# A change to a kernel

A Trainium2 kernel in raw Bass. Each change is traced through the code before it is run; then its result is given, and at the end why.

## The inputs

From the reference program:

~~~python
kernel_name = 'mk_seq_preln_d1_jaxref_r8_2db59b'
_drawn_inputs = setup_inputs
def setup_inputs(seed: int=0):
    np.random.seed(seed)
    _w = jnp.asarray
    def _L0_attn_setup():
        import jax, jax.numpy as jnp
        import numpy as np
        EMBED_DIM = 128
        key = jax.random.key(seed)
        ks = jax.random.split(key, 9)
        B, S, D = (4, 512, EMBED_DIM)
        s = 1.0 / np.sqrt(D)
        inp = {'x': jax.random.normal(ks[0], (B, S, D), dtype=jnp.float32)}
        names = ['q', 'k', 'v', 'out']
        for i, n in enumerate(names):
            inp[f'w_{n}'] = jax.random.uniform(ks[1 + 2 * i], (D, D), jnp.float32, -s, s)
            inp[f'b_{n}'] = jax.random.uniform(ks[2 + 2 * i], (D,), jnp.float32, -s, s)
        return inp
    _L0_attn_in = _L0_attn_setup()
    def _L0_ffn_setup():
        import jax, jax.numpy as jnp
        import numpy as np
        B, S, H, I, E = (2, 512, 128, 64, 8)
        key = jax.random.key(seed)
        ks = jax.random.split(key, 5)
        scale_h = 1.0 / np.sqrt(H)
        scale_i = 1.0 / np.sqrt(I)
        return {'hidden_states': jax.random.normal(ks[0], (B, S, H), dtype=jnp.float32), 'gate_w': jax.random.normal(ks[1], (E, H), dtype=jnp.float32) * scale_h, 'w_gate': jax.random.normal(ks[2], (E, I, H), dtype=jnp.float32) * scale_h, 'w_up': jax.random.normal(ks[3], (E, I, H), dtype=jnp.float32) * scale_h, 'w_down': jax.random.normal(ks[4], (E, H, I), dtype=jnp.float32) * scale_i}
    _L0_ffn_in = _L0_ffn_setup()
    _d = {'L0_attn_x': _L0_attn_in['x'], 'L0_attn_w_q': _L0_attn_in['w_q'], 'L0_attn_b_q': _L0_attn_in['b_q'], 'L0_attn_w_k': _L0_attn_in['w_k'], 'L0_attn_b_k': _L0_attn_in['b_k'], 'L0_attn_w_v': _L0_attn_in['w_v'], 'L0_attn_b_v': _L0_attn_in['b_v'], 'L0_attn_w_out': _L0_attn_in['w_out'], 'L0_attn_b_out': _L0_attn_in['b_out'], 'L0_ffn_gate_w': _L0_ffn_in['gate_w'], 'L0_ffn_w_gate': _L0_ffn_in['w_gate'], 'L0_ffn_w_up': _L0_ffn_in['w_up'], 'L0_ffn_w_down': _L0_ffn_in['w_down']}
    _x0 = _d['L0_attn_x']
    _d['L0_attn_x'] = jax.random.normal(jax.random.fold_in(jax.random.key(seed), 1), (8, 256, 128), dtype=_x0.dtype)
    del _x0
    return _d
def setup_inputs(seed=0):
    import zlib
    import numpy as np
    out = dict(_drawn_inputs(seed))
    spreads = {}
    factors = {'L0_attn_b_q': 4.869, 'L0_attn_b_k': 8.0}
    for name, (base, spread) in spreads.items():
        noise = np.random.default_rng([zlib.crc32(name.encode()), seed]).standard_normal(out[name].shape)
        drawn = base * np.exp(spread * noise) if base else spread * noise
        out[name] = jnp.asarray(drawn.astype(out[name].dtype))
    for name, factor in factors.items():
        out[name] = (out[name] * factor).astype(out[name].dtype)
    return out
~~~

## The kernel

This version passes the check below.

~~~python
from contextlib import ExitStack
import concourse.bass as bass
from concourse import mybir
F32 = mybir.dt.float32
F32R = mybir.dt.float32r
BF16 = mybir.dt.bfloat16
ALU = mybir.AluOpType
ACT = mybir.ActivationFunctionType
AX_X = mybir.AxisListType.X
P = 128
D = 128
BATCHES, SEQ = 8, 256
EXPERTS, HIDDEN = 8, 64
BT = SEQ // P
TILES = BATCHES * BT
CHUNKS = EXPERTS * HIDDEN // P
PER_CHUNK = P // HIDDEN
SCALE = float(D) ** -0.5
EPS = 1e-5
PENALTY = -1e30
LOOPED = 3
AHEAD = 2 * BT
PAIRS = (BATCHES - LOOPED) // 2
WQ, WK, WV, WOT, BQ, BK, BV = 0, D, 2 * D, 3 * D, 4 * D, 4 * D + 1, 4 * D + 2
ATTN_COLS = 4 * D + 3
def layer_kernel(nc, x, attn_w, bo, gate_up_t, down_t, router_t, out):
    with ExitStack() as ctx:
        def sb(name, shape, dt=F32):
            return ctx.enter_context(nc.sbuf_tensor(name, shape, dt))
        def bank(name):
            return ctx.enter_context(nc.psum_tensor(name, [P, 512], F32))
        def sem(name):
            return ctx.enter_context(nc.semaphore(name))
        x_all = sb("x_all", [P, TILES, D])
        x_bias = sb("x_bias", [P, TILES, D])
        x_mid = sb("x_mid", [P, TILES, D])
        y_all = sb("y_all", [P, TILES, D])
        attn_sb = sb("attn_sb", [P, ATTN_COLS])
        bo_row = sb("bo_row", [1, D])
        gate_up = sb("gate_up", [P, 2, CHUNKS, P])
        gate_up_hi = sb("gate_up_hi", [P, 2, CHUNKS, P], F32R)
        gate_up_lo = sb("gate_up_lo", [P, 2, CHUNKS, P], F32R)
        down_w = sb("down_w", [P, CHUNKS, D])
        router_w = sb("router_w", [P, EXPERTS])
        ident = sb("ident", [P, P])
        ones = sb("ones", [P, P])
        bv_wide = sb("bv_wide", [P, P])
        bq_wide = sb("bq_wide", [P, P])
        prefer = sb("prefer", [P, BT, EXPERTS])
        penalty = sb("penalty", [EXPERTS, CHUNKS, PER_CHUNK, HIDDEN], BF16)
        scratch = sb("scratch", [1, 1])
        eps = sb("eps", [P, TILES])
        half_neg = sb("half_neg", [P, TILES])
        m_sb = sb("m_sb", [P, D])
        q_bias = sb("q_bias", [P, 1])
        vo_sb = sb("vo_sb", [P, D + 1])
        out_bias = sb("out_bias", [P, D])
        qk_bias = sb("qk_bias", [P, 1])
        stats1 = sb("stats1", [P, TILES, 6])
        mv1 = sb("mv1", [P, TILES, 2])
        rstd1 = sb("rstd1", [P, TILES])
        shift1 = sb("shift1", [P, TILES])
        xn = sb("xn", [P, 2, BT, D])
        xn_t = sb("xn_t", [P, 2, SEQ])
        q_t = sb("q_t", [P, 2, SEQ])
        vo = sb("vo", [P, 2, BT, D + 1])
        shift = sb("shift", [P, 2, BT])
        neg_max = sb("neg_max", [P, 2, BT])
        neg_max_less = sb("neg_max_less", [P, 2, BT])
        exp_bias = sb("exp_bias", [P, 2, BT])
        probs = sb("probs", [P, 2, BT, SEQ])
        row_sum = sb("row_sum", [P, 2, BT])
        row_inv = sb("row_inv", [P, 2, BT])
        probs_t = sb("probs_t", [P, 2, BT, SEQ])
        stats2 = sb("stats2", [P, 2, BT, 6])
        mv2 = sb("mv2", [P, 2, BT, 2])
        var2 = sb("var2", [P, 2, BT])
        rstd2 = sb("rstd2", [P, 2, BT])
        centred = sb("centred", [P, 2, BT, D])
        xm = sb("xm", [P, 2, BT, D])
        xm_t = sb("xm_t", [P, 2, SEQ])
        top = sb("top", [P, 2, BT])
        is_top = sb("is_top", [P, 2, BT, EXPERTS])
        ranked = sb("ranked", [P, 2, BT, EXPERTS])
        first = sb("first", [P, 2, BT])
        unrouted = sb("unrouted", [P, 2, BT, EXPERTS])
        exp_top = sb("exp_top", [P, 2, BT])
        exp_top1 = sb("exp_top1", [P, 2, BT])
        route_w = sb("route_w", [P, 2, BT])
        xs = sb("xs", [P, 2, BT, D])
        xs_hi = sb("xs_hi", [P, 2, SEQ], F32R)
        xs_lo = sb("xs_lo", [P, 2, SEQ], F32R)
        unrouted_t = sb("unrouted_t", [EXPERTS, 2, SEQ], BF16)
        hid_t = sb("hid_t", [P, 2, CHUNKS, SEQ])
        tanh_g = sb("tanh_g", [P, 2, SEQ])
        silu2 = sb("silu2", [P, 2, SEQ])
        turn_bank = bank("turn_bank")
        query_bank = bank("query_bank")
        score_bank = bank("score_bank")
        probs_bank = bank("probs_bank")
        attn_bank = bank("attn_bank")
        even_bank, odd_bank = bank("gate_up_even"), bank("gate_up_odd")
        down_bank = bank("down_bank")
        loop_banks = (even_bank, odd_bank, attn_bank, even_bank)
        wide_banks = (even_bank, odd_bank, score_bank, probs_bank)
        x_first_in, x_rest_in = sem("x_first_in"), sem("x_rest_in")
        attn_in, bo_in, gate_up_in, down_in, router_in = (
            sem("attn_in"), sem("bo_in"), sem("gate_up_in"), sem("down_in"), sem("router_in"))
        out_stored = sem("out_stored")
        filled, wide_set = sem("filled"), sem("wide_set")
        ident_set, penalty_set, prefer_set = sem("ident_set"), sem("penalty_set"), sem("prefer_set")
        m_multiplied, vo_w_multiplied, bias_multiplied = (
            sem("m_multiplied"), sem("vo_w_multiplied"), sem("bias_multiplied"))
        m_ready, vo_w_ready, bias_ready = sem("m_ready"), sem("vo_w_ready"), sem("bias_ready")
        split_hi, split_ready = sem("split_hi"), sem("split_ready")
        stats1_done, mv1_done, var1_done, rstd1_done, shift1_done = (
            sem("stats1_done"), sem("mv1_done"), sem("var1_done"), sem("rstd1_done"), sem("shift1_done"))
        xn_done, xn_turned, xn_t_ready = sem("xn_done"), sem("xn_turned"), sem("xn_t_ready")
        q_multiplied, q_ready = sem("q_multiplied"), sem("q_ready")
        vo_multiplied, vo_ready = sem("vo_multiplied"), sem("vo_ready")
        scored, max_done, less_done, bias_done, exp_done = (
            sem("scored"), sem("max_done"), sem("less_done"), sem("bias_done"), sem("exp_done"))
        shift_done, row_inv_done, x_bias_ready = sem("shift_done"), sem("row_inv_done"), sem("x_bias_ready")
        probs_turned, probs_t_ready = sem("probs_turned"), sem("probs_t_ready")
        attended, x_mid_done = sem("attended"), sem("x_mid_done")
        stats2_done, mv2_done, var2_done, rstd2_done, xm_done = (
            sem("stats2_done"), sem("mv2_done"), sem("var2_done"), sem("rstd2_done"), sem("xm_done"))
        centred_done = sem("centred_done")
        xm_turned, xm_t_ready = sem("xm_turned"), sem("xm_t_ready")
        logits_done, top_done, top_exp_done = sem("logits_done"), sem("top_done"), sem("top_exp_done")
        is_top_done, ranked_done, first_done, unrouted_done = (
            sem("is_top_done"), sem("ranked_done"), sem("first_done"), sem("unrouted_done"))
        exp_top1_done, route_w_done = sem("exp_top1_done"), sem("route_w_done")
        unrouted_turned, unrouted_t_ready = sem("unrouted_turned"), sem("unrouted_t_ready")
        xs_done, xs_turned, xs_hi_ready, xs_lo_ready = (
            sem("xs_done"), sem("xs_turned"), sem("xs_hi_ready"), sem("xs_lo_ready"))
        gate_up_done, tanh_done, silu_done, hid_done = (
            sem("gate_up_done"), sem("tanh_done"), sem("silu_done"), sem("hid_done"))
        down_done, y_done = sem("down_done"), sem("y_done")
        x_dram = x.rearrange("b (h p) d -> p (b h) d", p=P)
        out_dram = out.rearrange("b (h p) d -> p (b h) d", p=P)
        def batch_tiles(buffer, b):
            return buffer[:, bass.ds(b * BT, BT), :]
        def tile_of(buffer, b, t):
            return buffer[:, bass.ds(b * BT + t, 1), :].rearrange("p a d -> p (a d)")
        def cols(t, width=P):
            return slice(t * width, (t + 1) * width)
        block = ctx.enter_context(nc.Block())
        @block.sync
        def _(sp):
            sp.dma_start(x_all[:, 0:AHEAD, :], x_dram[:, 0:AHEAD, :]).then_inc(x_first_in, 16)
            sp.dma_start(x_all[:, AHEAD:TILES, :], x_dram[:, AHEAD:TILES, :]).then_inc(x_rest_in, 16)
            sp.dma_start(down_w[:, :, :], down_t.rearrange("(c p) d -> p c d", p=P)).then_inc(down_in, 16)
            with sp.Fori(0, BATCHES) as h:
                sp.wait_ge(y_done, h + 1)
                sp.dma_start(batch_tiles(out_dram, h), batch_tiles(y_all, h)).then_inc(out_stored, 16)
            sp.wait_ge(out_stored, 16 * BATCHES)
        @block.gpsimd
        def _(pool):
            nc.gpsimd.memset(ident[:, :], 0.0).then_inc(ident_set, 1)
            pool.wait_ge(ident_set, 1)
            nc.gpsimd.affine_select(out=ident[:, :], in_=ident[:, :], compare_op=ALU.not_equal, fill=1.0,
                                    base=0, pattern=[[-1, P]], channel_multiplier=1).then_inc(ident_set, 1)
            def inverse_std1(lo, hi, step):
                pool.wait_ge(mv1_done, hi)
                nc.gpsimd.tensor_tensor(rstd1[:, lo:hi], mv1[:, lo:hi, 1], eps[:, lo:hi], ALU.add
                                        ).then_inc(var1_done, 1)
                pool.wait_ge(var1_done, step)
                nc.gpsimd.tensor_tensor(rstd1[:, lo:hi], rstd1[:, lo:hi], half_neg[:, lo:hi], ALU.pow
                                        ).then_inc(rstd1_done, 1)
            def inverse_std2(j, p):
                pool.wait_ge(mv2_done, j + 1)
                nc.gpsimd.tensor_tensor(var2[:, p, :], mv2[:, p, :, 1], eps[:, 0:BT], ALU.add
                                        ).then_inc(var2_done, 1)
                pool.wait_ge(var2_done, j + 1)
                nc.gpsimd.tensor_tensor(rstd2[:, p, :], var2[:, p, :], half_neg[:, 0:BT], ALU.pow
                                        ).then_inc(rstd2_done, 1)
            def normalise2(j, p):
                def spread(v):
                    return v.rearrange("p (t a) -> p t a", a=1).broadcast_to([P, BT, D])
                nc.gpsimd.tensor_tensor(centred[:, p, :, :], batch_tiles(x_mid, j), spread(mv2[:, p, :, 0]),
                                        ALU.subtract).then_inc(centred_done, 1)
                pool.wait_ge(centred_done, j + 1)
                nc.gpsimd.tensor_tensor(xm[:, p, :, :], centred[:, p, :, :], spread(rstd2[:, p, :]),
                                        ALU.mult).then_inc(xm_done, 1)
            def add_bias(i):
                bias = out_bias[:, :].rearrange("p (a d) -> p a d", a=1).broadcast_to([P, BT, D])
                nc.gpsimd.tensor_tensor(batch_tiles(x_bias, i), batch_tiles(x_all, i), bias, ALU.add
                                        ).then_inc(x_bias_ready, 1)
            pool.wait_ge(filled, 3)
            inverse_std1(0, AHEAD, 1)
            nc.gpsimd.memset(penalty[:, :, :, :], 0.0).then_inc(penalty_set, 1)
            pool.wait_ge(penalty_set, 1)
            nc.gpsimd.affine_select(out=penalty[:, :, :, :], in_=penalty[:, :, :, :], compare_op=ALU.not_equal,
                                    fill=PENALTY, base=0,
                                    pattern=[[-PER_CHUNK, CHUNKS], [-1, PER_CHUNK], [0, HIDDEN]],
                                    channel_multiplier=1).then_inc(penalty_set, 1)
            nc.gpsimd.iota(prefer[:, :, :], pattern=[[0, BT], [-1, EXPERTS]], base=EXPERTS,
                           channel_multiplier=0, allow_small_or_imprecise_dtypes=True).then_inc(prefer_set, 1)
            inverse_std1(AHEAD, LOOPED * BT, 2)
            inverse_std1(LOOPED * BT, TILES, 3)
            pool.wait_ge(x_rest_in, 16)
            pool.wait_ge(bias_ready, 1)
            for b in range(LOOPED):
                add_bias(b)
            pool.wait_ge(split_hi, 1)
            nc.gpsimd.tensor_tensor(gate_up_lo[:, :, :, :], gate_up[:, :, :, :],
                                    gate_up_hi[:, :, :, :].bitcast(F32), ALU.subtract).then_inc(split_ready, 1)
            for b in range(LOOPED):
                inverse_std2(b, b % 2)
                normalise2(b, b % 2)
            with pool.Fori(0, PAIRS) as pair:
                for p in range(2):
                    add_bias(pair * 2 + (LOOPED + p))
                    inverse_std2(pair * 2 + (LOOPED + p), 1 - p)
                    normalise2(pair * 2 + (LOOPED + p), 1 - p)
            add_bias(BATCHES - 1)
            inverse_std2(BATCHES - 1, 1)
            normalise2(BATCHES - 1, 1)
        @block.scalar
        def _(act):
            act.dma_start(attn_sb[:, :], attn_w).then_inc(attn_in, 16)
            act.dma_start(bo_row[:, :], bo).then_inc(bo_in, 16)
            act.dma_start(gate_up[:, :, :, :], gate_up_t.rearrange("d (a c p) -> d a c p", a=2, p=P)
                          ).then_inc(gate_up_in, 16)
            act.dma_start(router_w[:, :], router_t).then_inc(router_in, 16)
            nc.scalar.preload_act_table(ACT.Exp)
            def keep_vo_product():
                product = odd_bank
                act.wait_ge(vo_w_multiplied, 1)
                nc.scalar.activation(vo_sb[:, 0:D], product[:, 0:D], ACT.Copy)
                nc.scalar.activation(vo_sb[:, D:D + 1], product[:, D:D + 1], ACT.Copy, scale=SCALE
                                     ).then_inc(vo_w_ready, 1)
            def keep_biases():
                products = even_bank
                act.wait_ge(bias_multiplied, 1)
                nc.scalar.activation(qk_bias[:, :], products[:, D:D + 1], ACT.Copy, scale=SCALE)
                nc.scalar.activation(out_bias[:, :], products[:, 0:D], ACT.Copy).then_inc(bias_ready, 1)
            def normalise1(i, p):
                for t in range(BT):
                    tile = bass.ds(i * BT + t, 1)
                    last = nc.scalar.activation(xn[:, p, t, :], tile_of(x_all, i, t), ACT.Identity,
                                                scale=rstd1[:, tile], bias=shift1[:, tile])
                last.then_inc(xn_done, 1)
            def keep_xn(i, p, source=turn_bank):
                act.wait_ge(xn_turned, i + 1)
                nc.scalar.activation(xn_t[:, p, :], source[:, 0:SEQ], ACT.Copy).then_inc(xn_t_ready, 1)
            def keep_q(i, p, source=query_bank):
                act.wait_ge(q_multiplied, i + 1)
                nc.scalar.activation(q_t[:, p, :], source[:, 0:SEQ], ACT.Identity, scale=SCALE,
                                     bias=q_bias[:, 0:1]).then_inc(q_ready, 1)
            def keep_vo(i, p, source=probs_bank):
                act.wait_ge(vo_multiplied, i + 1)
                nc.scalar.activation(vo[:, p, :, :],
                                     source[:, 0:BT * (D + 1)].rearrange("p (t n) -> p t n", t=BT),
                                     ACT.Copy).then_inc(vo_ready, 1)
            def exponents(i, p, source=score_bank, tiles=range(BT)):
                act.wait_ge(bias_done, i + 1)
                for t in tiles:
                    last = nc.scalar.activation(probs[:, p, t, :], source[:, cols(t, SEQ)], ACT.Exp,
                                                bias=exp_bias[:, p, t:t + 1], accum_out=row_sum[:, p, t:t + 1])
                if t == BT - 1:
                    last.then_inc(exp_done, 1)
            def keep_probs(i, p, source=probs_bank):
                act.wait_ge(probs_turned, i + 1)
                nc.scalar.activation(probs_t[:, p, :, :], source[:, :].rearrange("p (j i) -> p j i", j=BT),
                                     ACT.Copy).then_inc(probs_t_ready, 1)
            def keep_xm(j, p):
                act.wait_ge(xm_turned, j + 1)
                nc.scalar.activation(xm_t[:, p, :], turn_bank[:, 0:SEQ], ACT.Copy).then_inc(xm_t_ready, 1)
            def exp_of_top(j, p):
                act.wait_ge(top_done, j + 1)
                nc.scalar.activation(exp_top[:, p, :], top[:, p, :], ACT.Exp, scale=-1.0).then_inc(top_exp_done, 1)
            def weigh_xm(j, p):
                act.wait_ge(route_w_done, j + 1)
                for t in range(BT):
                    last = nc.scalar.activation(xs[:, p, t, :], xm[:, p, t, :], ACT.Copy,
                                                scale=route_w[:, p, t:t + 1])
                last.then_inc(xs_done, 1)
            def keep_unrouted(j, p):
                act.wait_ge(unrouted_turned, j + 1)
                nc.scalar.activation(unrouted_t[:, p, :], query_bank[0:EXPERTS, 0:SEQ], ACT.Copy
                                     ).then_inc(unrouted_t_ready, 1)
            def round_xs(j, p):
                act.wait_ge(xs_turned, j + 1)
                nc.scalar.activation(xs_hi[:, p, :], turn_bank[:, 0:SEQ], ACT.Copy).then_inc(xs_hi_ready, 1)
            def tanh_of_gate(h, c, banks=loop_banks):
                act.wait_ge(gate_up_done, CHUNKS * h + c + 1)
                if c >= 2 or banks is wide_banks:
                    act.wait_ge(silu_done, CHUNKS * h + c - 1)
                nc.scalar.activation(tanh_g[:, c % 2, :], banks[c][:, 0:SEQ], ACT.Tanh, scale=0.5
                                     ).then_inc(tanh_done, 1)
            def round_weights():
                act.wait_ge(gate_up_in, 16)
                nc.scalar.activation(gate_up_hi[:, :, :, :], gate_up[:, :, :, :], ACT.Copy).then_inc(split_hi, 1)
            keep_vo_product()
            keep_xn(0, 0)
            keep_xn(1, 1, attn_bank)
            keep_q(0, 0)
            keep_vo(0, 0)
            keep_q(1, 1, turn_bank)
            keep_biases()
            keep_vo(1, 1, attn_bank)
            act.wait_ge(shift1_done, 1)
            act.wait_ge(xn_done, 2)
            normalise1(2, 0)
            exponents(0, 0)
            keep_xn(2, 0, even_bank)
            keep_probs(0, 0)
            keep_q(2, 0, odd_bank)
            exponents(1, 1, down_bank)
            keep_probs(1, 1, query_bank)
            keep_vo(2, 0, turn_bank)
            round_weights()
            exponents(2, 0, even_bank)
            keep_xm(0, 0)
            keep_probs(2, 0, odd_bank)
            exp_of_top(0, 0)
            act.wait_ge(shift1_done, 2)
            normalise1(3, 1)
            weigh_xm(0, 0)
            keep_unrouted(0, 0)
            round_xs(0, 0)
            def one_pass(i, j, h, a, p):
                keep_xn(i, a, query_bank)
                keep_xm(j, a)
                tanh_of_gate(h, 0)
                keep_q(i, a)
                exp_of_top(j, a)
                keep_vo(i, a)
                tanh_of_gate(h, 1)
                exponents(i, a, tiles=[0])
                tanh_of_gate(h, 2)
                exponents(i, a, tiles=[1])
                tanh_of_gate(h, 3)
                weigh_xm(j, a)
                keep_probs(i, a)
                keep_unrouted(j, a)
                round_xs(j, a)
            with act.Fori(0, PAIRS) as pair:
                for p in range(2):
                    one_pass(pair * 2 + (LOOPED + p), pair * 2 + (LOOPED + p - 2), pair * 2 + (LOOPED + p - 3),
                             1 - p, p)
                    normalise1(pair * 2 + (LOOPED + p + 1), p)
            one_pass(7, 5, 4, 1, 0)
            tanh_of_gate(5, 0, wide_banks)
            for j, h in ((6, 5), (7, 6)):
                keep_xm(j, j % 2)
                tanh_of_gate(h, 1, wide_banks)
                exp_of_top(j, j % 2)
                tanh_of_gate(h, 2, wide_banks)
                weigh_xm(j, j % 2)
                keep_unrouted(j, j % 2)
                tanh_of_gate(h, 3, wide_banks)
                round_xs(j, j % 2)
                tanh_of_gate(h + 1, 0, wide_banks)
            for c in range(1, CHUNKS):
                tanh_of_gate(7, c, wide_banks)
        @block.vector
        def _(dve):
            nc.vector.memset(eps[:, :], EPS).then_inc(filled, 1)
            nc.vector.memset(half_neg[:, :], -0.5).then_inc(filled, 1)
            nc.vector.memset(ones[:, :], 1.0).then_inc(filled, 1)
            def statistics1(lo, hi):
                for t in range(lo, hi):
                    nc.vector.bn_stats(stats1[:, t, :], x_all[:, t, :]).then_inc(stats1_done, 1)
                for t in range(lo, hi):
                    dve.wait_ge(stats1_done, t + 1)
                    nc.vector.bn_aggr(mv1[:, t, :], stats1[:, t, :]).then_inc(mv1_done, 1)
            def mean_shift(lo, hi, step):
                dve.wait_ge(rstd1_done, step + 1)
                nc.vector.scalar_tensor_tensor(out=shift1[:, lo:hi], in0=mv1[:, lo:hi, 0], scalar=-1.0,
                                               in1=rstd1[:, lo:hi], op0=ALU.mult, op1=ALU.mult
                                               ).then_inc(shift1_done, 1)
            def row_shift(i, p):
                dve.wait_ge(vo_ready, i + 1)
                nc.vector.tensor_scalar(shift[:, p, :], vo[:, p, :, D], qk_bias[:, 0:1], None, ALU.add
                                        ).then_inc(shift_done, 1)
            def row_maxima(i, p, source=score_bank):
                dve.wait_ge(scored, i + 1)
                nc.vector.tensor_reduce(neg_max[:, p, :], source[:, :].rearrange("p (t j) -> p t j", t=BT),
                                        AX_X, ALU.max, negate=True).then_inc(max_done, 1)
            def less_shift(i, p):
                dve.wait_ge(shift_done, i + 1)
                dve.wait_ge(max_done, i + 1)
                nc.vector.tensor_tensor(neg_max_less[:, p, :], neg_max[:, p, :], shift[:, p, :], ALU.subtract
                                        ).then_inc(less_done, 1)
            def exponent_bias(i, p):
                dve.wait_ge(less_done, i + 1)
                nc.vector.tensor_tensor(exp_bias[:, p, :], neg_max_less[:, p, :], shift[:, p, :], ALU.add
                                        ).then_inc(bias_done, 1)
            def row_inverse(i, p):
                dve.wait_ge(exp_done, i + 1)
                nc.vector.reciprocal(row_inv[:, p, :], row_sum[:, p, :]).then_inc(row_inv_done, 1)
            def add_attention(i, p, source=attn_bank):
                dve.wait_ge(x_bias_ready, i + 1)
                dve.wait_ge(row_inv_done, i + 1)
                dve.wait_ge(attended, i + 1)
                for t in range(BT):
                    last = nc.vector.scalar_tensor_tensor(
                        out=tile_of(x_mid, i, t), in0=source[:, cols(t)], scalar=row_inv[:, p, t:t + 1],
                        in1=tile_of(x_bias, i, t), op0=ALU.mult, op1=ALU.add)
                last.then_inc(x_mid_done, 1)
            def carry_wait():
                nc.vector.memset(scratch[:, :], 0.0)
            def statistics2(j, p):
                dve.wait_ge(x_mid_done, j + 1)
                carry_wait()
                for t in range(BT):
                    last = nc.vector.bn_stats(stats2[:, p, t, :], tile_of(x_mid, j, t))
                last.then_inc(stats2_done, 1)
            def moments2(j, p):
                dve.wait_ge(stats2_done, j + 1)
                carry_wait()
                for t in range(BT):
                    last = nc.vector.bn_aggr(mv2[:, p, t, :], stats2[:, p, t, :])
                last.then_inc(mv2_done, 1)
            def normalise1(i, p):
                for t in range(BT):
                    last = nc.vector.tensor_scalar(xn[:, p, t, :], x_all[:, i * BT + t, :],
                                                   mv1[:, i * BT + t, 0:1], rstd1[:, i * BT + t:i * BT + t + 1],
                                                   ALU.subtract, ALU.mult)
                last.then_inc(xn_done, 1)
            def choose_expert(j, p, source=query_bank):
                logits = source[:, 0:BT * EXPERTS].rearrange("p (t e) -> p t e", t=BT)
                def spread(v):
                    return v[:, p, :].rearrange("p (t a) -> p t a", a=1).broadcast_to([P, BT, EXPERTS])
                dve.wait_ge(logits_done, j + 1)
                nc.vector.tensor_reduce(top[:, p, :], logits, AX_X, ALU.max).then_inc(top_done, 1)
                dve.wait_ge(top_done, j + 1)
                nc.vector.tensor_tensor(is_top[:, p, :, :], logits, spread(top), ALU.is_equal
                                        ).then_inc(is_top_done, 1)
                dve.wait_ge(is_top_done, j + 1)
                nc.vector.tensor_tensor(ranked[:, p, :, :], is_top[:, p, :, :], prefer[:, :, :], ALU.mult
                                        ).then_inc(ranked_done, 1)
                dve.wait_ge(ranked_done, j + 1)
                nc.vector.tensor_reduce(first[:, p, :], ranked[:, p, :, :], AX_X, ALU.max).then_inc(first_done, 1)
                dve.wait_ge(first_done, j + 1)
                nc.vector.tensor_tensor(unrouted[:, p, :, :], ranked[:, p, :, :], spread(first), ALU.not_equal
                                        ).then_inc(unrouted_done, 1)
            def one_and_exp_of_top(j, p):
                dve.wait_ge(top_exp_done, j + 1)
                nc.vector.tensor_scalar(exp_top1[:, p, :], exp_top[:, p, :], 1.0, None, ALU.add
                                        ).then_inc(exp_top1_done, 1)
            def weight_of_expert(j, p):
                dve.wait_ge(exp_top1_done, j + 1)
                nc.vector.reciprocal(route_w[:, p, :], exp_top1[:, p, :]).then_inc(route_w_done, 1)
            def rest_of_xs(j, p):
                dve.wait_ge(xs_hi_ready, j + 1)
                nc.vector.tensor_tensor(xs_lo[:, p, :], turn_bank[:, 0:SEQ], xs_hi[:, p, :].bitcast(F32),
                                        ALU.subtract).then_inc(xs_lo_ready, 1)
            def hidden(h, p, c, banks=loop_banks):
                gate_up_bank = banks[c]
                dve.wait_ge(tanh_done, CHUNKS * h + c + 1)
                nc.vector.scalar_tensor_tensor(out=silu2[:, c % 2, :], in0=tanh_g[:, c % 2, :], scalar=1.0,
                                               in1=gate_up_bank[:, 0:SEQ], op0=ALU.add, op1=ALU.mult
                                               ).then_inc(silu_done, 1)
                dve.wait_ge(silu_done, CHUNKS * h + c + 1)
                nc.vector.scalar_tensor_tensor(out=hid_t[:, p, c, :], in0=gate_up_bank[:, SEQ:2 * SEQ], scalar=0.5,
                                               in1=silu2[:, c % 2, :], op0=ALU.mult, op1=ALU.mult
                                               ).then_inc(hid_done, 1)
            def add_experts(h):
                dve.wait_ge(down_done, h + 1)
                nc.vector.tensor_tensor(batch_tiles(y_all, h),
                                        down_bank[:, 0:BT * D].rearrange("p (t d) -> p t d", t=BT),
                                        batch_tiles(x_mid, h), ALU.add).then_inc(y_done, 1)
            def keep_m():
                dve.wait_ge(m_multiplied, 1)
                nc.vector.tensor_copy(m_sb[:, :], even_bank[:, 0:D]).then_inc(m_ready, 1)
                nc.vector.tensor_scalar(q_bias[:, :], even_bank[:, D:D + 1], SCALE, None, ALU.mult
                                        ).then_inc(m_ready, 1)
            dve.wait_ge(x_first_in, 16)
            statistics1(0, AHEAD)
            dve.wait_ge(attn_in, 16)
            nc.vector.tensor_copy(bv_wide[:, :], attn_sb[:, BV:BV + 1].broadcast_to([P, P])).then_inc(wide_set, 1)
            nc.vector.tensor_copy(bq_wide[:, :], attn_sb[:, BQ:BQ + 1].broadcast_to([P, P])).then_inc(wide_set, 1)
            keep_m()
            dve.wait_ge(rstd1_done, 1)
            normalise1(0, 0)
            normalise1(1, 1)
            dve.wait_ge(x_rest_in, 16)
            statistics1(AHEAD, LOOPED * BT)
            statistics1(LOOPED * BT, LOOPED * BT + 4)
            mean_shift(AHEAD, LOOPED * BT, 1)
            statistics1(LOOPED * BT + 4, TILES)
            dve.wait_ge(bias_ready, 1)
            row_maxima(0, 0)
            row_shift(0, 0)
            less_shift(0, 0)
            exponent_bias(0, 0)
            row_maxima(1, 1, down_bank)
            row_shift(1, 1)
            less_shift(1, 1)
            exponent_bias(1, 1)
            mean_shift(LOOPED * BT, TILES, 2)
            row_inverse(0, 0)
            add_attention(0, 0)
            statistics2(0, 0)
            moments2(0, 0)
            row_inverse(1, 1)
            row_maxima(2, 0, even_bank)
            row_shift(2, 0)
            less_shift(2, 0)
            exponent_bias(2, 0)
            add_attention(1, 1, score_bank)
            statistics2(1, 1)
            moments2(1, 1)
            dve.wait_ge(prefer_set, 1)
            choose_expert(0, 0)
            one_and_exp_of_top(0, 0)
            weight_of_expert(0, 0)
            row_inverse(2, 0)
            add_attention(2, 0, down_bank)
            rest_of_xs(0, 0)
            statistics2(2, 0)
            moments2(2, 0)
            def one_pass(i, j, h, a, p):
                hidden(h, p, 0)
                choose_expert(j, a, attn_bank)
                row_maxima(i, a)
                row_shift(i, a)
                one_and_exp_of_top(j, a)
                less_shift(i, a)
                weight_of_expert(j, a)
                exponent_bias(i, a)
                hidden(h, p, 1)
                hidden(h, p, 2)
                hidden(h, p, 3)
                row_inverse(i, a)
                rest_of_xs(j, a)
            with dve.Fori(0, PAIRS) as pair:
                for p in range(2):
                    i, j, h = pair * 2 + (LOOPED + p), pair * 2 + (LOOPED + p - 2), pair * 2 + (LOOPED + p - 3)
                    one_pass(i, j, h, 1 - p, p)
                    add_attention(i, 1 - p)
                    add_experts(h)
                    statistics2(i, 1 - p)
                    moments2(i, 1 - p)
            one_pass(7, 5, 4, 1, 0)
            add_attention(7, 1)
            add_experts(4)
            hidden(5, 1, 0, wide_banks)
            statistics2(7, 1)
            moments2(7, 1)
            for j, h in ((6, 5), (7, 6)):
                choose_expert(j, j % 2)
                one_and_exp_of_top(j, j % 2)
                weight_of_expert(j, j % 2)
                hidden(h, h % 2, 1, wide_banks)
                hidden(h, h % 2, 2, wide_banks)
                rest_of_xs(j, j % 2)
                hidden(h, h % 2, 3, wide_banks)
                hidden(h + 1, 1 - h % 2, 0, wide_banks)
                add_experts(h)
            for c in range(1, CHUNKS):
                hidden(7, 1, c, wide_banks)
            add_experts(7)
        @block.tensor
        def _(pe):
            wq, wk, wv, wo_t = (attn_sb[:, w:w + D] for w in (WQ, WK, WV, WOT))
            def m_product():
                pe.wait_ge(attn_in, 16)
                nc.tensor.matmul(even_bank[:, 0:D], wq, wk, start=True, stop=True)
                nc.tensor.matmul(even_bank[:, D:D + 1], wk, attn_sb[:, BQ:BQ + 1], start=True, stop=True
                                 ).then_inc(m_multiplied, 1)
            def vo_product():
                nc.tensor.matmul(odd_bank[:, 0:D], wv, wo_t, start=True, stop=True)
                nc.tensor.matmul(odd_bank[:, D:D + 1], wq, attn_sb[:, BK:BK + 1], start=True, stop=True
                                 ).then_inc(vo_w_multiplied, 1)
            def bias_products():
                biases = even_bank
                pe.wait_ge(m_ready, 2)
                pe.wait_ge(wide_set, 2)
                nc.tensor.matmul(biases[:, D:D + 1], bq_wide[:, :], attn_sb[:, BK:BK + 1], start=True, stop=True)
                pe.wait_ge(filled, 3)
                pe.wait_ge(bo_in, 16)
                nc.tensor.matmul(biases[:, 0:D], bv_wide[:, :], wo_t, start=True, stop=False)
                nc.tensor.matmul(biases[:, 0:D], ones[0:1, :], bo_row[:, :], start=False, stop=True
                                 ).then_inc(bias_multiplied, 1)
            def turn(source, p, done, target=turn_bank):
                for t in range(BT):
                    last = nc.tensor.transpose(target[:, cols(t)], source[:, p, t, :], ident[:, :])
                last.then_inc(done, 1)
            def turn_xn(i, p, target=turn_bank):
                pe.wait_ge(xn_done, i + 1)
                turn(xn, p, xn_turned, target)
            def query(i, p, target=query_bank):
                pe.wait_ge(xn_t_ready, i + 1)
                nc.tensor.matmul(target[:, 0:SEQ], m_sb[:, :], xn_t[:, p, :], start=True, stop=True
                                 ).then_inc(q_multiplied, 1)
            def value(i, p, target=probs_bank):
                pe.wait_ge(xn_t_ready, i + 1)
                for t in range(BT):
                    last = nc.tensor.matmul(target[:, cols(t, D + 1)], xn_t[:, p, cols(t)], vo_sb[:, :],
                                            start=True, stop=True)
                last.then_inc(vo_multiplied, 1)
            def scores(i, p, target=score_bank):
                pe.wait_ge(q_ready, i + 1)
                for t in range(BT):
                    last = nc.tensor.matmul(target[:, cols(t, SEQ)], q_t[:, p, cols(t)], xn_t[:, p, :],
                                            start=True, stop=True)
                last.then_inc(scored, 1)
            def turn_probs(i, p, target=probs_bank):
                pe.wait_ge(vo_ready, i + 1)
                pe.wait_ge(exp_done, i + 1)
                for j in range(BT):
                    for t in range(BT):
                        last = nc.tensor.transpose(target[:, j * SEQ + t * P:j * SEQ + (t + 1) * P],
                                                   probs[:, p, t, cols(j)], ident[:, :])
                last.then_inc(probs_turned, 1)
            def attend(i, p, target=attn_bank):
                pe.wait_ge(probs_t_ready, i + 1)
                for t in range(BT):
                    for j in range(BT):
                        last = nc.tensor.matmul(target[:, cols(t)], probs_t[:, p, j, cols(t)],
                                                vo[:, p, j, 0:D], start=(j == 0), stop=(j == BT - 1))
                last.then_inc(attended, 1)
            def turn_xm(j, p):
                pe.wait_ge(xm_done, j + 1)
                turn(xm, p, xm_turned)
            def logits(j, p, target=query_bank):
                pe.wait_ge(xm_t_ready, j + 1)
                for t in range(BT):
                    last = nc.tensor.matmul(target[:, cols(t, EXPERTS)], xm_t[:, p, cols(t)],
                                            router_w[:, :], start=True, stop=True)
                last.then_inc(logits_done, 1)
            def turn_unrouted(j, p):
                pe.wait_ge(unrouted_done, j + 1)
                for t in range(BT):
                    last = nc.tensor.transpose(query_bank[0:EXPERTS, cols(t)], unrouted[:, p, t, :], ident[:, :])
                last.then_inc(unrouted_turned, 1)
            def turn_xs(j, p):
                pe.wait_ge(xs_done, j + 1)
                turn(xs, p, xs_turned)
            def gate_and_up(h, p, c, banks=loop_banks):
                target = banks[c]
                if c == 0:
                    pe.wait_ge(xs_lo_ready, h + 1)
                    pe.wait_ge(unrouted_t_ready, h + 1)
                if banks is wide_banks:
                    pe.wait_ge(hid_done, max(CHUNKS * 5, CHUNKS * h + c + 1 - CHUNKS))
                elif banks[c] in banks[:c]:
                    pe.wait_ge(hid_done, CHUNKS * h + banks.index(banks[c]) + 1)
                for which in range(2):
                    half = target[:, cols(which, SEQ)]
                    w_hi, w_lo = gate_up_hi[:, which, c, :], gate_up_lo[:, which, c, :]
                    if which == 0:
                        nc.tensor.matmul(half, penalty[:, c, :, :].rearrange("e s i -> e (s i)"),
                                         unrouted_t[:, p, :], start=True, stop=False)
                    nc.tensor.matmul(half, w_lo, xs_hi[:, p, :], start=(which == 1), stop=False)
                    nc.tensor.matmul(half, w_hi, xs_lo[:, p, :], start=False, stop=False)
                    last = nc.tensor.matmul(half, w_hi, xs_hi[:, p, :], start=False, stop=True)
                last.then_inc(gate_up_done, 1)
            def down(h, p, t, chunks):
                pe.wait_ge(hid_done, CHUNKS * h + chunks[-1] + 1)
                for c in chunks:
                    last = nc.tensor.matmul(down_bank[:, cols(t)], hid_t[:, p, c, cols(t)], down_w[:, c, :],
                                            start=(c == 0), stop=(c == CHUNKS - 1))
                if t == BT - 1 and c == CHUNKS - 1:
                    last.then_inc(down_done, 1)
            every = list(range(CHUNKS))
            m_product()
            vo_product()
            pe.wait_ge(ident_set, 2)
            turn_xn(0, 0)
            turn_xn(1, 1, attn_bank)
            query(0, 0)
            pe.wait_ge(vo_w_ready, 1)
            value(0, 0)
            query(1, 1, turn_bank)
            scores(0, 0)
            bias_products()
            value(1, 1, attn_bank)
            scores(1, 1, down_bank)
            pe.wait_ge(bias_ready, 1)
            turn_xn(2, 0, even_bank)
            turn_probs(0, 0)
            query(2, 0, odd_bank)
            value(2, 0, turn_bank)
            attend(0, 0)
            scores(2, 0, even_bank)
            turn_probs(1, 1, query_bank)
            attend(1, 1, score_bank)
            turn_xm(0, 0)
            turn_probs(2, 0, odd_bank)
            pe.wait_ge(router_in, 16)
            logits(0, 0)
            attend(2, 0, down_bank)
            turn_unrouted(0, 0)
            turn_xs(0, 0)
            pe.wait_ge(split_ready, 1)
            pe.wait_ge(penalty_set, 2)
            pe.wait_ge(down_in, 16)
            def one_pass(i, j, h, a, p):
                pe.wait_ge(unrouted_t_ready, h + 1)
                turn_xn(i, a, query_bank)
                pe.wait_ge(xs_lo_ready, h + 1)
                turn_xm(j, a)
                gate_and_up(h, p, 0)
                query(i, a)
                pe.wait_ge(x_mid_done, i)
                logits(j, a, attn_bank)
                value(i, a)
                scores(i, a)
                gate_and_up(h, p, 1)
                pe.wait_ge(is_top_done, j + 1)
                gate_and_up(h, p, 2)
                gate_and_up(h, p, 3)
                turn_unrouted(j, a)
                down(h, p, 0, [0, 1])
                turn_probs(i, a)
                down(h, p, 0, [2])
                turn_xs(j, a)
                down(h, p, 0, [3])
                attend(i, a)
                down(h, p, 1, every)
            with pe.Fori(0, PAIRS) as pair:
                for p in range(2):
                    one_pass(pair * 2 + (LOOPED + p), pair * 2 + (LOOPED + p - 2), pair * 2 + (LOOPED + p - 3),
                             1 - p, p)
            one_pass(7, 5, 4, 1, 0)
            gate_and_up(5, 1, 0, wide_banks)
            for j, h in ((6, 5), (7, 6)):
                turn_xm(j, j % 2)
                gate_and_up(h, h % 2, 1, wide_banks)
                logits(j, j % 2)
                gate_and_up(h, h % 2, 2, wide_banks)
                gate_and_up(h, h % 2, 3, wide_banks)
                turn_unrouted(j, j % 2)
                turn_xs(j, j % 2)
                down(h, h % 2, 0, every[:-1])
                gate_and_up(h + 1, 1 - h % 2, 0, wide_banks)
                down(h, h % 2, 0, every[-1:])
                down(h, h % 2, 1, every)
            for c in every[1:]:
                gate_and_up(7, 1, c, wide_banks)
            pe.wait_ge(y_done, 7)
            down(7, 1, 0, every[:-1])
            down(7, 1, 0, every[-1:])
            down(7, 1, 1, every)
def kernel(**inputs):
    import numpy as np
    import concourse.bacc as bacc
    from concourse.bass_utils import run_bass_kernel_spmd
    def f32(name):
        return np.asarray(inputs[name])
    def column(name):
        return f32(name).reshape(D, 1)
    arrays = {
        "x": f32("L0_attn_x"),
        "attn_w": np.concatenate([f32("L0_attn_w_q"), f32("L0_attn_w_k"), f32("L0_attn_w_v"), f32("L0_attn_w_out").T,
                                  column("L0_attn_b_q"), column("L0_attn_b_k"), column("L0_attn_b_v")], axis=1),
        "bo": f32("L0_attn_b_out").reshape(1, D),
        "gate_up_t": np.concatenate([f32("L0_ffn_w_gate").reshape(EXPERTS * HIDDEN, D).T,
                                     f32("L0_ffn_w_up").reshape(EXPERTS * HIDDEN, D).T], axis=1),
        "down_t": f32("L0_ffn_w_down").transpose(0, 2, 1).reshape(EXPERTS * HIDDEN, D),
        "router_t": f32("L0_ffn_gate_w").T,
    }
    nc = bacc.Bacc("TRN2", target_bir_lowering=False, num_devices=1)
    sent, args = {}, []
    for name, a in arrays.items():
        a = np.ascontiguousarray(a)
        sent[f"in_{name}"] = a
        args.append(nc.dram_tensor(f"in_{name}", a.shape, mybir.dt.from_np(a.dtype), kind="ExternalInput").ap())
    out = nc.dram_tensor("out_x", [BATCHES, SEQ, D], F32, kind="ExternalOutput").ap()
    layer_kernel(nc, *args, out)
    result = run_bass_kernel_spmd(nc, [sent], core_ids=[0])
    return result.results[0]["out_x"]
~~~

## The check

Each version is built for the chip and then run in the instruction-level simulator with its race detector on. The run must end, and the outputs must be finite and agree with the reference within bounds. A version can fail by a data race, a semaphore race, a deadlock, NaN or inf, wrong values, a read of memory that it has not written, or a refusal by the build. The simulator fills memory that was never written with NaN and refuses most reads of bytes that still belong to an earlier tile. The race detector takes semaphore waits and drains, with what follows from them, as order. Queue order serves between TensorE's matmuls and transposes, except in the row-tile case below; on another engine it does not order a compute instruction's write after an earlier compute instruction's read, whatever the distance. It also counts as data races, when nothing orders them, two engines on one PSUM bank and 32-partition quadrant, reads included; two matmuls from different row tiles of one tiling mode into one bank and quadrant; and two Pool instructions in which different Q7 cores both read or both write the same 16 partitions, the cores being counted from each operand's start partition. A wait on an engine's compute instruction covers its earlier compute instructions. Most reads of SBUF or PSUM bytes last written under another tensor's name are refused, padding included.

## Change 1, to the kernel above

~~~diff
--- before.py
+++ after.py
@@ -200,12 +200,12 @@
             inverse_std1(AHEAD, LOOPED * BT, 2)
             inverse_std1(LOOPED * BT, TILES, 3)
             pool.wait_ge(x_rest_in, 16)
+            pool.wait_ge(split_hi, 1)
+            nc.gpsimd.tensor_tensor(gate_up_lo[:, :, :, :], gate_up[:, :, :, :],
+                                    gate_up_hi[:, :, :, :].bitcast(F32), ALU.subtract).then_inc(split_ready, 1)
             pool.wait_ge(bias_ready, 1)
             for b in range(LOOPED):
                 add_bias(b)
-            pool.wait_ge(split_hi, 1)
-            nc.gpsimd.tensor_tensor(gate_up_lo[:, :, :, :], gate_up[:, :, :, :],
-                                    gate_up_hi[:, :, :, :].bitcast(F32), ALU.subtract).then_inc(split_ready, 1)
             for b in range(LOOPED):
                 inverse_std2(b, b % 2)
                 normalise2(b, b % 2)
@@ -298,25 +298,23 @@
             keep_xn(1, 1, attn_bank)
             keep_q(0, 0)
             keep_vo(0, 0)
+            round_weights()
+            keep_biases()
             keep_q(1, 1, turn_bank)
-            keep_biases()
+            exponents(0, 0)
             keep_vo(1, 1, attn_bank)
-            act.wait_ge(shift1_done, 1)
-            act.wait_ge(xn_done, 2)
-            normalise1(2, 0)
-            exponents(0, 0)
             keep_xn(2, 0, even_bank)
             keep_probs(0, 0)
             keep_q(2, 0, odd_bank)
             exponents(1, 1, down_bank)
             keep_probs(1, 1, query_bank)
             keep_vo(2, 0, turn_bank)
-            round_weights()
             exponents(2, 0, even_bank)
             keep_xm(0, 0)
             keep_probs(2, 0, odd_bank)
             exp_of_top(0, 0)
-            act.wait_ge(shift1_done, 2)
+            act.wait_ge(shift1_done, 1)
+            act.wait_ge(xn_done, 3)
             normalise1(3, 1)
             weigh_xm(0, 0)
             keep_unrouted(0, 0)
@@ -367,8 +365,8 @@
                 for t in range(lo, hi):
                     dve.wait_ge(stats1_done, t + 1)
                     nc.vector.bn_aggr(mv1[:, t, :], stats1[:, t, :]).then_inc(mv1_done, 1)
-            def mean_shift(lo, hi, step):
-                dve.wait_ge(rstd1_done, step + 1)
+            def mean_shift(lo, hi):
+                dve.wait_ge(rstd1_done, 3)
                 nc.vector.scalar_tensor_tensor(out=shift1[:, lo:hi], in0=mv1[:, lo:hi, 0], scalar=-1.0,
                                                in1=rstd1[:, lo:hi], op0=ALU.mult, op1=ALU.mult
                                                ).then_inc(shift1_done, 1)
@@ -481,18 +479,19 @@
             dve.wait_ge(x_rest_in, 16)
             statistics1(AHEAD, LOOPED * BT)
             statistics1(LOOPED * BT, LOOPED * BT + 4)
-            mean_shift(AHEAD, LOOPED * BT, 1)
             statistics1(LOOPED * BT + 4, TILES)
+            row_maxima(0, 0)
             dve.wait_ge(bias_ready, 1)
-            row_maxima(0, 0)
             row_shift(0, 0)
             less_shift(0, 0)
             exponent_bias(0, 0)
+            dve.wait_ge(rstd1_done, 2)
+            normalise1(2, 0)
             row_maxima(1, 1, down_bank)
             row_shift(1, 1)
             less_shift(1, 1)
             exponent_bias(1, 1)
-            mean_shift(LOOPED * BT, TILES, 2)
+            mean_shift(LOOPED * BT, TILES)
             row_inverse(0, 0)
             add_attention(0, 0)
             statistics2(0, 0)
@@ -667,9 +666,9 @@
             query(0, 0)
             pe.wait_ge(vo_w_ready, 1)
             value(0, 0)
-            query(1, 1, turn_bank)
             scores(0, 0)
             bias_products()
+            query(1, 1, turn_bank)
             value(1, 1, attn_bank)
             scores(1, 1, down_bank)
             pe.wait_ge(bias_ready, 1)
~~~

### Trace

1. Hunks in the diff's order.
 - Pool: the `gate_up_lo` subtraction (waits `split_hi`, increments `split_ready`) moves ahead of the `bias_ready` wait and three `add_bias` calls.
 - ACT: `round_weights` and `keep_biases` move ahead of `keep_q(1, 1, turn_bank)`; `exponents(0, 0)` moves ahead of `keep_vo(1, 1, attn_bank)`; `normalise1(2, 0)` with waits `shift1_done` 1 and `xn_done` 2 goes; before `normalise1(3, 1)` the waits become `shift1_done` 1 and `xn_done` 3.
 - DVE: `mean_shift` loses `step` and waits `rstd1_done` 3; one call remains, over columns 6 to 15; `row_maxima(0, 0)` precedes the `bias_ready` wait; `normalise1(2, 0)` is added behind `rstd1_done` 2.
 - PE: `query(1, 1, turn_bank)` moves behind `bias_products`.

2. Pool. Does the subtraction read landed bytes? `pool.wait_ge(split_hi, 1)` is met by `round_weights`, which itself did `act.wait_ge(gate_up_in, 16)`, so both `gate_up` and `gate_up_hi` are ordered. The Pool operands nearby start at partition 0, so each Q7 core keeps its own partitions. `add_bias` still follows `x_rest_in` and `bias_ready`.

3. Could the earlier `split_hi` wait close a cycle? Pool reaches it after `inverse_std1` step 3, which needs `mv1_done` 16. DVE issues all 16 aggregates before `row_maxima(0, 0)`, and step 1 needs only 4. ACT reaches `round_weights` after `keep_vo(0, 0)`, which needs PE's `value(0, 0)`; nothing there needs Pool beyond `rstd1_done` 1 and `ident_set` 2, both earlier. This link is open.

4. ACT `keep_biases` next needs `bias_multiplied` 1. On PE, `scores(0, 0)` needs `q_ready` 1 from the earlier `keep_q(0, 0)`; `bias_products` needs `m_ready` 2, `wide_set` 2, `filled` 3 and `bo_in`, all from early DVE work or DMA. Then `query(1)` needs `xn_t_ready` 2, already issued on ACT. `keep_q(1)` follows, so `scores(1, 1, down_bank)` gets `q_ready` 2.

5. Does `exponents(0, 0)` wait for something behind it? It needs `bias_done` 1: `scored` 1, `bias_ready` 1 (just given), `vo_ready` 1 (given). `keep_vo(1)` comes later, but DVE asks for `vo_ready` 2 only in `row_shift(1, 1)`, after `exponent_bias(0, 0)`. No cycle.

6. Banks under the new order. `query(1)` overwrites `turn_bank`, read by `keep_xn(0, 0)`; `pe.wait_ge(xn_t_ready, 2)` covers that. `value(1)` overwrites `attn_bank` read by `keep_xn(1, 1, attn_bank)`, same wait. `attend(0, 0)` reuses `attn_bank` after `probs_t_ready` 1, from `keep_probs(0, 0)`, which ACT issues after `keep_vo(1)`. `value(2, 0, turn_bank)` waits `xn_t_ready` 3, behind `keep_q(1)`. `even_bank` is rewritten by `turn_xn(2)` behind `pe.wait_ge(bias_ready, 1)`. `score_bank`: the DVE read precedes ACT's through `bias_done`, and `attend(1, 1, score_bank)` needs `probs_t_ready` 2, after both.

7. `row_maxima(0, 0)` without the `bias_ready` wait: it reads only `score_bank` behind `scored` 1. `qk_bias` is first read in `row_shift`, still behind `bias_ready`, whose increment sits on the later of the two ACT copies.

8. New DVE `normalise1(2, 0)`. It writes `xn[:, 0]`, which PE read in `turn_xn(0, 0)`. Is that write after the read? `dve.wait_ge(scored, 1)` in `row_maxima(0, 0)` is met by a PE matmul after that transpose, and a wait covers earlier instructions of the engine. Its inputs: `x_all` tiles 4 and 5 behind `x_rest_in`; `rstd1` columns 4 and 5 behind `rstd1_done` 2; `mv1` is DVE's own output. The Trainium skill's VectorE page says queue position does not make such a read safe, so a semaphore chain is needed: Pool waited `mv1_done` 6 before that increment. It exists.

9. `xn_done` counts: DVE gives 1, 2, 3; PE `turn_xn(2)` asks 3. ACT's `normalise1(3, 1)` gives 4 only after `act.wait_ge(xn_done, 3)`, so no other increment can serve for the third. Loop trips: pair 0 turns 3 and 4 (asks 4, 5), the last pair turns 5 and 6, the tail turns 7 (asks 8); ACT normalises 4 to 7 in the loop, giving 8.

10. `shift1` columns 4 and 5 are now unwritten. ACT's first use is `i * BT + t` = 6, the last 15, inside the call's range. `shift1_done` reaches 1 in all and the only wait asks 1. That increment follows `rstd1_done` 3 and DVE's `x_rest_in` wait, so ACT's reads of `rstd1` and `x_all` are ordered. ACT's `xn[:, 1]` write follows PE's transpose through `keep_xn(1)`.

11. Values: `(x - mean) * rstd` equals the affine form up to rounding. The riskiest new access is the `xn[:, 0]` overwrite, closed by `dve.wait_ge(scored, i + 1)`. Nothing found stays open, so the forecast is a pass.

Verdict before the run: it passes the check (chance of passing: 93 in 100).

### Result

The version failed with a data race.

~~~text
PsumBankConflict: PSUM bank conflict (core 0): PE WRITE(turn_bank) and the earlier Activation READ(turn_bank) both use PSUM bank 0, partitions 0-31, and nothing orders them: the earlier instruction is Activation instruction #24 and engine PE is only synchronized with Activation instructions through #23.
Prior Instruction I-238 : ACT Activation wait:S[vo_multiplied]>=3 out=[dt.float32@vo_set:[[516, 128], [1, 258]]] in=[dt.float32@turn_bank_set:[[512, 128], [1, 258]], 0, 1, 0] func=ActivationFunctionType.Copy  update:S[vo_ready]++1
Current Instruction I-1108 :  PE Matmult wait:S[xm_done]>=1 out=[dt.float32@turn_bank_set:[[512, 128], [1, 128]]] in=[dt.float32@ident_set:[[128, 128], [1, 128]], dt.float32@xm_set:[[512, 128], [1, 128]]] start_tensor_calc=True stop_tensor_calc=True is_transpose=True tile_size=(128, 128) tile_position=(0, 0) 
~~~

## Trying a fix

The message reports `turn_xm(0, 0)` on PE, behind `xm_done` 1, overwriting `turn_bank` (bank 0) while Activation #24, `keep_vo(2, 0, turn_bank)`, may still read it. PE's latest Activation wait is `probs_t_ready` 2 in `attend(1, 1, score_bank)`, met by `keep_probs(1, 1, query_bank)`, #23. Before the change, Pool waited `split_hi` before `normalise2(0, 0)`, and `round_weights` stood behind that `keep_vo`, so `xm_done` implied the read. Moving `round_weights` ahead of `keep_biases` removed this order. PE must wait for `vo_ready` 3, the increment on the read itself, before the transpose. Waiting there keeps the early rounding; `turn_probs(2, 0, odd_bank)` asks the same count one step too late. The other prologue bank reuses keep their own waits.

~~~diff
--- before.py
+++ after.py
@@ -681,4 +681,5 @@
             turn_probs(1, 1, query_bank)
             attend(1, 1, score_bank)
+            pe.wait_ge(vo_ready, 3)
             turn_xm(0, 0)
             turn_probs(2, 0, odd_bank)
~~~

`vo_ready` reaches 3 only with `keep_vo(2, 0, turn_bank)`, so the transpose follows its read. That copy needs `value(2, 0, turn_bank)` and, through `keep_probs(1, 1, query_bank)`, `turn_probs(1, 1, query_bank)`; PE issues both before the new wait, so no cycle forms. Counts stay unchanged. The remaining risk is another order that came only through the old `split_hi` placement; a pass over the prologue's banks and slots found none. Chance of passing: 92 in 100.

The patched version passed the check.

The pass confirms that `pe.wait_ge(vo_ready, 3)` closes the reported pair and that the check finds no other fault behind it; the patched version was not run on a chip. The wait cures the fault and keeps every hunk of the change. It gives up PE's freedom to start `turn_xm(0, 0)` before that copy ends. Placing `turn_probs(2, 0, odd_bank)`, with its own `vo_ready` wait, ahead of `turn_xm(0, 0)` would also order the pair, but it adds `exp_done` 3.

## Why change 1 failed

The rule that decides is the check's, and the Trainium skill's PSUM page gives it too: two engines on one bank and quadrant need a semaphore between them. A wait on an engine's compute instruction covers that engine's earlier compute instructions, and this alone protected the copy before the change. The page reports collisions and wrong reads on trn2, so a chip that overlaps the two is harmed; whether this timing overlaps was not run.

The trace in hindsight. Step 6 stopped too soon. It followed `turn_bank` to `value(2, 0, turn_bank)`, although the next writer of that bank, `turn_xm(0, 0)`, was printed and its reader `keep_vo(2, 0, turn_bank)` stood between. No step visited that pair.

Steps 2 and 3 looked at `pool.wait_ge(split_hi, 1)` only for its data and for cycles. They did not ask which ACT reads the old place of `round_weights()` had covered for whoever later waits on `xm_done`. Listing the ACT calls before it in the old order, and then PE's waits up to `turn_xm(0, 0)`, would have shown the missing wait that the patched version supplies.

Step 11's "Nothing found stays open" therefore rested on an incomplete bank list. The counts in steps 8 to 10 hold.

To carry over. When a semaphore-raising instruction moves earlier on its engine, list the instructions it used to follow, and check that every later access on another engine that conflicts with theirs is still ordered after them, directly or through other engines. Between two engines, a conflict in SBUF mostly needs a write to the same bytes; on one PSUM bank and quadrant any two accesses by different engines conflict, reads included.
